# A change to a kernel

A Trainium2 kernel in Tile for eight cores. Each change is traced through the code before it is run; then its result is given, and at the end why.

## The inputs

From the reference program:

~~~python
kernel_name = 'mk_xattn_seq_d1_seqx_r2_03d48e'
~~~

The reference program's inputs, by name, type and shape, before any split over the cores:

~~~text
x: bfloat16 [4, 1024, 1024]
ctx_2048: bfloat16 [4, 1601, 1024]
mask_Bx1xSxS2_ff0: bfloat16 [4, 1, 1024, 1601]
L0_xattn_Wq: bfloat16 [1024, 1024]
L0_xattn_bq: bfloat16 [1024]
L0_xattn_Wk: bfloat16 [1024, 256]
L0_xattn_bk: bfloat16 [256]
L0_xattn_Wv: bfloat16 [1024, 256]
L0_xattn_bv: bfloat16 [256]
L0_xattn_Wo: bfloat16 [1024, 1024]
L0_xattn_bo: bfloat16 [1024]
L0_xattn_gamma: bfloat16 [1024]
L0_xattn_beta: bfloat16 [1024]
~~~

## The kernel

This version passes the check below. Parts that the changes do not touch are left out, as marked.

~~~python
from contextlib import ExitStack
from concourse import bass, mybir
from concourse.libnrt import PhysicalAddress, logical_to_physical_core_id
from concourse.kernels.custom_comms.mesh import tile_mesh_allgather_device
from concourse.masks import make_identity
from concourse.replica_groups import get_dma_mask_from_physical
F32 = mybir.dt.float32
BF16 = mybir.dt.bfloat16
AF = mybir.ActivationFunctionType
ALU = mybir.AluOpType
P = 128
S = 1601
NS = 13
H = 1024
LB = 4
EPS = 1e-6
NARMS = 128
PB = 22
PB2 = 17
SCALE = 32 ** -0.5
# ... lines 21 to 28 left out
def rows(s):
    return min(P, S - s * P)
def kernel(tc, ins, outs):
# ... lines 32 to 35 left out
    wq, wk, wv, wo = (ins["L0_xattn_W" + c] for c in "qkvo")
    bq, bk, bv, bo = (ins["L0_xattn_b" + c] for c in "qkvo")
# ... lines 38 to 41 left out
    with outer:
        const = outer.enter_context(tc.sbuf_pool(name="const", bufs=1))
        late = outer.enter_context(ExitStack())
        ec = es.enter_context
        outer.push(es)
        two = ec(tc.sbuf_pool(name="two", bufs=2))
        four = ec(tc.sbuf_pool(name="four", bufs=4))
        pp = ec(tc.sbuf_pool(name="pp", bufs=PB))
        ps_s = ec(tc.psum_pool(name="ps_s", bufs=3))
        ps_m = ec(tc.psum_pool(name="ps_m", bufs=1))
        x_sb = const.tile([P, LB, H], BF16, name="x_sb")
        wqp = const.tile([P, 2, 8, 4, P], BF16, name="wqp")
        wk_sb = const.tile([P, 8, 256], BF16, name="wk_sb")
        wv_sb = const.tile([P, 8, 256], BF16, name="wv_sb")
        brow = const.tile([10, P], BF16, name="brow")
        bvb = const.tile([P, 256], BF16, name="bvb")
        ctxT = const.tile([P, 8, NS * P], BF16, name="ctxT")
        KT = const.tile([P, 2, NS * P], BF16, name="KT")
# ... lines 60 to 74 stand in the diff
        pp2 = early.enter_context(tc.sbuf_pool(name="pp2", bufs=PB2, side="right"))
        ps2 = ExitStack()
        outer.push(ps2)
        ps_x = [ps2.enter_context(tc.psum_pool(name="ps_x", bufs=1))]
        x_r = x.rearrange("(b p) h -> p b h", p=P)
# ... lines 80 to 82 left out
        wo_r = wo[:, :].rearrange("(k p) n -> p k n", p=P)
# ... lines 84 to 87 left out
        def load_ctx(s):
            t = pp2.tile([P, H], BF16, name="q")
            ctx_nat[s] = t
            n = rows(s)
            ld(out=t[:n, :], in_=ctx[s * P : s * P + n, :])
        def load_mask(lb):
            t = two.tile([P, S], BF16, name="maskn")
            mask_nat[lb] = t
            ld(out=t[:], in_=mask[lb * P : (lb + 1) * P, :])
        def load_x(lb):
            ld(out=x_sb[:, lb, :], in_=x_r[:, lb, :])
        def load_wq(c, i):
            t = pp2.tile([P, H], BF16, name="q")
# ... lines 101 to 117 left out
        ld(out=bvb[:], in_=bv[None, :].to_broadcast([P, 256]))
# ... lines 119 to 121 left out
        load_x(1)
        for i in range(4):
            load_wq(1, i)
        nc.vector.memset(warm[:], 0.0)
        make_identity(nc, ident[:])
# ... lines 127 to 132 stand in the diff
        onat = {}
        flip = [0]
        now = [-1]
        def misc(shape, dt):
            flip[0] ^= 1
            pool = ps_x[0] if ps_x and flip[0] else ps_m
            return pool.tile(shape, dt, name="m")
        def chunks(n, cost, fn):
            return [(cost, lambda i=i: fn(i)) for i in range(n)]
        def warmup(n):
            t = ps_s.tile([P, 2, 512], F32, name="s")
            for i in range(n):
                nc.tensor.matmul(t[:, i % 2, :], warm[:, 0:P], warm[:], start=True, stop=True)
        def bias_item():
            t = misc([P, 10], BF16)
            nc.tensor.transpose(t[:], brow[:], ident[:10, :10])
            nc.vector.tensor_copy(biasc[:], t[:])
        def xt_item(lb, op=nc.vector.tensor_copy):
            def f(i):
                t = misc([P, 8, P], BF16)
                for k in range(8):
                    nc.tensor.transpose(t[:, k, :], x_sb[:, lb, k * P : (k + 1) * P], ident[:])
                xT[lb] = four.tile([P, 8, P], BF16, name="xT")
                op(xT[lb][:], t[:])
            return chunks(1, 1024, f)
        def ct_item(s, op=nc.vector.tensor_copy):
            def f(i):
                n = rows(s)
                t = misc([P, 8, P], BF16)
                src = ctx_nat.pop(s)
                for k in range(8):
                    nc.tensor.transpose(t[:, k, :n], src[:n, k * P : (k + 1) * P], ident[:n, :n])
                op(ctxT[:, :, s * P : s * P + n], t[:, :, :n])
            return chunks(1, 1024, f)
        def q_item(lb, c):
            st = {}
            def f(i):
                if i == 0:
                    st["t"] = misc([P, 4, P], F32)
                t = st["t"]
                for k in (2 * i, 2 * i + 1):
                    for g in range(4):
                        nc.tensor.matmul(t[:, g, :], wqp[:, c, k, g, :], xT[lb][:, k, :], start=(g == 0 and k == 0), stop=(g == 3 and k == 7))
                if i == 3:
                    q = two.tile([P, 4, P], BF16, name="QT", bufs=3)
                    QT[lb, c] = q
                    nc.vector.tensor_tensor(q[:], t[:], biasc[:, 4 * c : 4 * c + 4, None].to_broadcast([P, 4, P]), ALU.add)
            return chunks(4, 1024, f)
        def qg_item(lb, c, g):
            def f(i):
                t = misc([P, P], F32)
                for k in range(8):
                    nc.tensor.matmul(t[:], wqp[:, c, k, g, :], xT[lb][:, k, :], start=k == 0, stop=k == 7)
                if g == 0:
                    QT[lb, c] = two.tile([P, 4, P], BF16, name="QT", bufs=3)
                nc.vector.tensor_scalar(QT[lb, c][:, g, :], t[:], biasc[:, 4 * c + g : 4 * c + g + 1], None, ALU.add)
            return chunks(1, 1024, f)
        def k_item(ss, c):
            st = {}
            def f(i):
                if i == 0:
                    st["t"] = misc([P, 4, P], F32)
                t = st["t"]
                s = ss[i]
                n = rows(s)
                for k in range(8):
                    nc.tensor.matmul(t[:, i, :n], wk_sb[:, k, c * P : (c + 1) * P], ctxT[:, k, s * P : s * P + n], start=(i == 0 and k == 0), stop=(i == len(ss) - 1 and k == 7))
                if i == len(ss) - 1:
                    w = sum(rows(a) for a in ss)
                    nc.vector.tensor_scalar(KT[:, c, ss[0] * P : ss[0] * P + w], t[:].rearrange("p a b -> p (a b)")[:, 0:w], biasc[:, 8 + c : 9 + c], None, ALU.add)
            return chunks(len(ss), 1024, f)
        v_done = {}
        def v_item(ss, c):
            st = {}
            def f(i):
                if i == 0:
                    st["t"] = misc([P, 4, P], F32)
                t = st["t"]
                s = ss[i]
                n = rows(s)
                for k in range(8):
                    nc.tensor.matmul(t[:n, i, :], ctxT[:, k, s * P : s * P + n], wv_sb[:, k, c * P : (c + 1) * P], start=(i == 0 and k == 0), stop=(i == len(ss) - 1 and k == 7))
                if i == len(ss) - 1:
                    m = len(ss)
                    nc.vector.tensor_tensor(
                        V[:n, ss[0] : ss[0] + m, 4 * c : 4 * c + 4, 0:32],
                        t[:n, 0:m, :].rearrange("p a (h d) -> p a h d", h=4),
                        bvb[:n, None, c * P : (c + 1) * P].to_broadcast([n, m, P]).rearrange("p a (h d) -> p a h d", h=4),
                        ALU.add,
                    )
                    v_done.update({(x, c): now[0] for x in ss})
            return chunks(len(ss), 1024, f)
        def m_item(lb, half):
            def f(i):
                if half == 0:
                    emT[lb] = four.tile([P, NS, P], BF16, name="emT")
                ss = list(range(0, 8)) if half == 0 else list(range(8, NS))
                t = misc([P, 8, P], BF16)
                for i, s in enumerate(ss):
                    n = rows(s)
                    nc.tensor.transpose(t[:n, i, :], mask_nat[lb][:, s * P : s * P + n], ident[:])
                if half == 0:
                    nc.scalar.activation(emT[lb][:, 0:8, :], t[:], AF.Exp)
                else:
                    nc.scalar.activation(emT[lb][:, 8:12, :], t[:, 0:4, :], AF.Exp)
                    nc.scalar.activation(emT[lb][:65, 12, :], t[:65, 4, :], AF.Exp)
            return chunks(1, 1024 if half == 0 else 640, f)
        def mask_range(lb, i):
            hf, kind = divmod(i, 3)
            m = mask_nat[lb][:, hf * 801 : min(S, hf * 801 + 801)]
            d = two.tile([P, 801], BF16, name="mscr", bufs=1)[:, 0 : min(801, S - hf * 801)]
            acc = mcnt[:, kind, lb, hf : hf + 1]
            if kind == 0:
                nc.vector.tensor_scalar(d, m, MASK_LO, 0.0, ALU.is_lt, ALU.add, accum_out=acc)
            elif kind == 1:
                nc.vector.tensor_scalar(d, m, MASK_OFF, 0.0, ALU.is_le, ALU.add, accum_out=acc)
            else:
                nc.vector.tensor_scalar(d, m, MASK_HI, 0.0, ALU.is_gt, ALU.add, accum_out=acc)
# ... lines 251 to 305 stand in the diff
        stt = {}
# ... lines 307 to 329 stand in the diff
        def op_item(lb, hf):
            st = {}
            cs = slice(hf * 512, hf * 512 + 512)
            def f(i):
                if i == 0:
                    st["t"] = misc([P, 512], F32)
                t = st["t"]
                for k in (2 * i, 2 * i + 1):
                    nc.tensor.matmul(t[:], oT[lb][:, k, :], L["wo"][:, k, cs], start=k == 0, stop=k == 7)
                if i == 3:
                    if hf == 0:
                        stt[lb] = two.tile([P, 2, 6], F32, name="stt")
# ... lines 342 to 373 stand in the diff
                sb = fe(tc.sbuf_pool(name="f_sb", bufs=2))
                psa = fe(tc.psum_pool(name="f_psa", bufs=4))
                psb = fe(tc.psum_pool(name="f_psb", bufs=2))
                fe(tc.manual_schedule())
                mine = nc.dram_tensor("f_mine", [LB * P, H], BF16)
                every = nc.dram_tensor("f_every", [8 * LB * P, H], BF16)
                for lb in range(LB):
                    mk = sb.tile([P, S], BF16, name="mk")
                    nc.sync.dma_start(out=mk[:], in_=mask[lb * P : (lb + 1) * P, :])
                    t = psa.tile([P, 8, P], BF16, name="pa")
                    for k in range(8):
                        nc.tensor.transpose(t[:, k, :], x_sb[:, lb, k * P : (k + 1) * P], ident[:])
                    xt = sb.tile([P, 8, P], BF16, name="xt")
                    nc.vector.tensor_copy(xt[:], t[:])
                    on = sb.tile([P, 32, 32], BF16, name="on")
                    for c in range(2):
# ... lines 390 to 394 left out
                        nc.vector.tensor_tensor(q[:], t[:], biasc[:, 4 * c : 4 * c + 4, None].to_broadcast([P, 4, P]), ALU.add)
                        for j in range(4):
                            for g in range(4):
                                r = slice(32 * j, 32 * j + 32)
                                sc = sb.tile([P, S], F32, name="sc")
                                for s0 in range(0, S, 512):
                                    n = min(512, S - s0)
                                    t = psa.tile([P, 512], F32, name="pa")
                                    nc.tensor.matmul(t[:, :n], q[r, g, :], KT[r, c, s0 : s0 + n], start=True, stop=True)
                                    nc.vector.scalar_tensor_tensor(sc[:, s0 : s0 + n], t[:, :n], SCALE, mk[:, s0 : s0 + n], ALU.mult, ALU.add)
                                top = sb.tile([P, 1], F32, name="top")
                                nc.vector.tensor_reduce(top[:], sc[:], mybir.AxisListType.X, ALU.max, negate=True)
                                pr = sb.tile([P, S], BF16, name="pr")
                                nc.scalar.activation(pr[:], sc[:], AF.Exp, bias=top[:])
                                pT = sb.tile([P, NS, P], BF16, name="pT")
                                for ss in (range(0, 8), range(8, NS)):
                                    t = psa.tile([P, 8, P], BF16, name="pa")
                                    for i, s in enumerate(ss):
                                        n = rows(s)
                                        nc.tensor.transpose(t[:n, i, :], pr[:, s * P : s * P + n], ident[:])
                                        nc.vector.tensor_copy(pT[:n, s, :], t[:n, i, :])
                                a = psb.tile([P, 33], F32, name="pb")
                                for s in range(NS):
                                    n = rows(s)
                                    nc.tensor.matmul(a[:], pT[:n, s, :], V[:n, s, 4 * c + j, 0:33], start=s == 0, stop=s == NS - 1)
                                rz = sb.tile([P, 1], F32, name="rz")
                                nc.vector.reciprocal(rz[:], a[:, 32:33])
                                nc.vector.tensor_scalar(on[:, 16 * c + 4 * j + g, :], a[:, 0:32], rz[:], None, ALU.mult)
                    t = psa.tile([P, 8, P], BF16, name="pa")
                    for k in range(8):
                        nc.tensor.transpose(t[:, k, :], on[:].rearrange("p h d -> p (h d)")[:, k * P : (k + 1) * P], ident[:])
                    ot = sb.tile([P, 8, P], BF16, name="ot")
                    nc.vector.tensor_copy(ot[:], t[:])
                    y = sb.tile([P, H], F32, name="y")
                    st = sb.tile([P, 2, 6], F32, name="st")
                    nc.vector.tensor_tensor(y[:], x_sb[:, lb, :], L["bo"][:], ALU.add)
                    for hf in range(2):
                        cs = slice(hf * 512, hf * 512 + 512)
                        t = psa.tile([P, 512], F32, name="pa")
                        for k in range(8):
                            nc.tensor.matmul(t[:], ot[:, k, :], L["wo"][:, k, cs], start=k == 0, stop=k == 7)
                        nc.vector.tensor_tensor(y[:, cs], t[:], y[:, cs], ALU.add)
                        nc.vector.bn_stats(st[:, hf, :], y[:, cs])
                    mv = sb.tile([P, 2], F32, name="mv")
                    nc.vector.bn_aggr(mv[:], st[:].rearrange("p a b -> p (a b)"))
                    rs = sb.tile([P, 1], F32, name="rs")
                    nc.vector.tensor_scalar(rs[:], mv[:, 1:2], EPS, None, ALU.add)
                    nc.gpsimd.tensor_tensor(rs[:], rs[:], mhalf[:], ALU.pow)
                    nc.vector.scalar_tensor_tensor(y[:], y[:], mv[:, 0:1], L["ga"][:], ALU.subtract, ALU.mult)
                    ob = sb.tile([P, H], BF16, name="ob")
                    nc.vector.scalar_tensor_tensor(ob[:], y[:], rs[:, 0:1], L["be"][:], ALU.mult, ALU.add)
# ... lines 446 to 472 stand in the diff
            g.tensor_scalar(okm[:, n : 2 * n], z, RZ_HI, None, ALU.is_le)
            g.tensor_copy(okm[:, 2 * n : 2 * n + 4 * LB], mok[:].rearrange("p a b c -> p (a b c)"))
            ok = const.tile([P, 1], F32, name="ok")
            nc.vector.tensor_reduce(ok[:], okm[:], mybir.AxisListType.X, ALU.min)
            okb = const.tile([P, 1], BF16, name="okb")
            g.tensor_copy(okb[:], ok[:])
            t = ps_m.tile([1, 1], F32, name="m")
# ... lines 480 to 488 stand in the diff
            nc.gpsimd.tensor_scalar(bad[:], low[:], float(P), None, ALU.is_lt)
            return bad
        def run(item):
            for _, f in item:
                f()
        warmup(10)
        bias_item()
        run(ct_item(0))
        run(k_item([0], 0))
        run(xt_item(0))
        for k in range(8):
# ... lines 500 to 518 stand in the diff
                add(t, t + 1, qg_item(1, 0, (5, 6, 8, 9).index(t)))
            if t in (3, 7, 10):
                add(t, 99, v_item([(3, 7, 10).index(t)], 0))
        add(11, 12, m_item(1, 0))
        add(11, 13, m_item(1, 1))
        for ss in ((3, 4), (5, 6), (7, 8), (9, 10), (11,), (12,)):
            add(11, 99, v_item(ss, 0))
        add(16, 23, xt_item(2))
        add(17, 24, q_item(2, 0))
        add(22, 25, m_item(2, 0))
        add(22, 26, m_item(2, 1))
        quads = [(0, 1, 2, 3), (4, 5, 6, 7), (8, 9, 10, 11), (12,)]
        add(26, 40, k_item(quads[0], 1))
        add(27, 36, xt_item(3))
        add(27, 37, q_item(3, 0))
        add(27, 40, k_item(quads[1], 1))
        add(34, 38, m_item(3, 0))
        add(34, 39, m_item(3, 1))
        add(28, 45, k_item(quads[2], 1))
        add(28, 48, k_item(quads[3], 1))
        add(36, 50, q_item(0, 1))
# ... lines 540 to 561 stand in the diff
        for s in range(9, NS):
            at(s - 8, load_ctx, s)
        for i in range(6):
            at(12 + i, mask_range, 0, i)
        at(4, load_mask, 1)
        for i in range(8):
            at(14 + i, perm_wq, 1, i, nc.vector.tensor_copy)
        at(12, load_x, 2)
        at(12, load_x, 3)
        for i in range(6):
            at(21 + i, mask_range, 1, i)
        at(18, load_mask, 2)
        for i in range(6):
            at(31 + i, mask_range, 2, i)
        at(28, load_mask, 3)
# ... lines 577 to 590 stand in the diff
                if not av_pool:
                    ps2.close()
                    ps_x.clear()
                    av_pool.append(ec(tc.psum_pool(name="ps_a", bufs=1)))
                av_chunk(*av.pop(0))
                used += 264
                n -= 1
            while av7 and n > 0 and not work and av_ready(av7[0], t):
                av_chunk(*av7.pop(0))
                used += 264
                n -= 1
            return used
        def step_work(t, budget):
            now[0] = t
# ... lines 605 to 612 stand in the diff
                e, d, item, ready = work[0]
                late_ = any(w[1] <= t for w in work)
                if not late_ and (e > t or left < 512 or (ready and not ready()) or ended >= (3 if ps_x else 1)):
                    break
                c, f = item.pop(0)
                f()
                left -= c
                if not item:
                    work.pop(0)
                    ended += 1
            if left > 264:
                run_av(t, int(left // 264))
# ... lines 625 to 631 stand in the diff
                        av_chunk(*av.pop(0))
                else:
                    run(work.pop(0)[2])
        for t in range(NT):
# ... lines 636 to 639 left out
            if t > 0:
                mult(t - 1, 1)
            step_work(t, 2200)
            if t + 1 < NT:
# ... lines 644 to 689 stand in the diff
        unsafe = nc.values_load(bad[0:1, 0:1], min_val=0, max_val=1, skip_runtime_bounds_check_because="the comparison yields 0 or 1")
        with tc.If(unsafe != 0):
            true_max_path()
~~~

## The check

Each version is built for the chip and then run in the instruction-level simulator with its race detector on. The run must end, and the outputs must be finite and agree with the reference within bounds. A version can fail by a data race, a semaphore race, a deadlock, NaN or inf, wrong values, a read of memory that it has not written, or a refusal by the build. The simulator fills memory that was never written with NaN and refuses most reads of bytes that still belong to an earlier tile. Tile gives a tile its slot at its first write; tiles of one tag take their slots in the order in which the code first writes them, while other ready work may be reordered; a deadlock over slots is found when the kernel is built.

## Change 1, to the kernel above

~~~diff
--- before.py
+++ after.py
@@ -60,15 +60,18 @@
         V = const.tile([P, NS, 8, 34], BF16, name="V")
         biasc = const.tile([P, 10], F32, name="biasc")
         mhalf = const.tile([P, 1], F32, name="mhalf")
-        rzall = const.tile([P, LB, 32], F32, name="rzall")
+        epst = const.tile([P, 1], F32, name="epst")
+        rzall = const.tile([P, LB + 1, 32], F32, name="rzall")
         mok = const.tile([P, 2, LB, 2], F32, name="mok")
         mcnt = const.tile([P, 3, LB, 2], F32, name="mcnt")
         ones = const.tile([P, 1], BF16, name="ones")
         warm = const.tile([P, 512], BF16, name="warm")
         flags = const.tile([1, 8, 16], F32, name="flags")
         ident = const.tile([P, P], BF16, name="ident")
-        recv = [nc.dram_tensor(f"recv{lb}", [8, P, H], BF16) for lb in range(LB)]
-        cc = ec(tc.collective(replica_groups=[list(range(8))], shared_outs=[r[:] for r in recv] + [flags[:]], sems=LB + 1))
+        blocks = [(0, P), (P, P), (2 * P, P), (3 * P, 64), (3 * P + 64, 64)]
+        NB = len(blocks)
+        recv = [nc.dram_tensor(f"recv{i}", [8, n, H], BF16) for i, (_, n) in enumerate(blocks)]
+        cc = ec(tc.collective(replica_groups=[list(range(8))], shared_outs=[r[:] for r in recv] + [flags[:]], sems=NB + 7))
         ec(tc.manual_schedule())
         early = ExitStack()
         outer.push(early)
@@ -127,6 +130,8 @@
         nc.vector.memset(V[:, :, :, 32:33], 1.0)
         nc.vector.memset(mhalf[:], -0.5)
         nc.vector.memset(ones[:], 1.0)
+        nc.vector.memset(rzall[:], 1.0)
+        nc.vector.memset(epst[:], EPS)
         xT = {}
         QT = {}
         emT = {}
@@ -251,55 +256,83 @@
         def mask_ok():
             nc.vector.tensor_tensor(mok[:, 0], mcnt[:, 0], mcnt[:, 1], ALU.is_equal)
             nc.vector.tensor_scalar(mok[:, 1], mcnt[:, 2], 0.0, None, ALU.is_equal)
-        phases = [(0, 0), (1, 0), (2, 0), (3, 0), (0, 1), (1, 1), (2, 1), (3, 1)]
-        steps = [(lb, c, s) for lb, c in phases for s in range(NS)]
+        phases = [(0, 0, 0, P), (1, 0, 0, P), (2, 0, 0, P), (3, 0, 0, P), (0, 1, 0, P), (1, 1, 0, P), (2, 1, 0, P), (3, 1, 0, 64), (3, 1, 64, 64)]
+        steps = []
+        for ph, (lb, c, l0, nl) in enumerate(phases):
+            w = P // nl
+            for s0 in range(0, NS, w):
+                steps.append((ph, tuple(range(s0, min(NS, s0 + w)))))
         NT = len(steps)
+        first = [min(t for t in range(NT) if steps[t][0] == ph) for ph in range(len(phases))]
         s_ps = {}
         p_sb = {}
         def scores(t):
-            lb, c, s = steps[t]
-            n = rows(s)
+            ph, ss = steps[t]
+            lb, c, l0, nl = phases[ph]
             tl = [ps_s.tile([P, 2, 512], F32, name="s") for _ in range(2)]
-            for j in range(4):
-                r = slice(32 * j, 32 * j + 32)
-                nc.tensor.matmul(tl[j // 2][:n, j % 2, :], KT[r, c, s * P : s * P + n], QT[lb, c][r].rearrange("p g l -> p (g l)"), start=True, stop=True)
+            for i, s in enumerate(ss):
+                n = rows(s)
+                for j in range(4):
+                    r = slice(32 * j, 32 * j + 32)
+                    q = QT[lb, c][r, :, l0 : l0 + nl]
+                    o = tl[j // 2][:n, j % 2, i * 4 * nl : (i + 1) * 4 * nl]
+                    if nl == P:
+                        q = q.rearrange("p g l -> p (g l)")
+                    else:
+                        o = o.rearrange("p (g l) -> p g l", g=4)
+                    nc.tensor.matmul(o, KT[r, c, s * P : s * P + n], q, start=i == 0, stop=i == len(ss) - 1)
             s_ps[t] = tl
         def expo(t, h):
-            lb, c, s = steps[t]
-            n = rows(s)
+            ph, ss = steps[t]
+            nl = phases[ph][3]
+            n = rows(ss[0])
+            w = len(ss) * 4 * nl
             pool = pp2 if (t < NS and h == 1) else pp
-            p = pool.tile([P, 8, P], BF16, name="q" if pool is pp2 else "p")
+            p = pool.tile([P, 2, 512], BF16, name="q" if pool is pp2 else "p")
             p_sb[t, h] = p
-            nc.scalar.activation(p[:n].rearrange("p a l -> p (a l)"), s_ps[t][h][:n].rearrange("p a l -> p (a l)"), AF.Exp, scale=SCALE)
+            if w == 512:
+                nc.scalar.activation(p[:n].rearrange("p a l -> p (a l)"), s_ps[t][h][:n].rearrange("p a l -> p (a l)"), AF.Exp, scale=SCALE)
+            else:
+                nc.scalar.activation(p[:n, :, 0:w], s_ps[t][h][:n, :, 0:w], AF.Exp, scale=SCALE)
         def on_pool(t, h):
-            return h == 1 and t < NT - 6 and (t < 13 or t % 2 == 1)
+            return h == 1 and t < NT - 8 and (t < 13 or t % 2 == 1)
         def mult(t, h):
-            lb, c, s = steps[t]
-            n = rows(s)
+            ph, ss = steps[t]
+            lb, c, l0, nl = phases[ph]
             p = p_sb[t, h]
             eng = nc.gpsimd if on_pool(t, h) else nc.vector
-            eng.tensor_tensor(p[:n], p[:n], emT[lb][:n, s, None, :].to_broadcast([n, 8, P]), ALU.mult)
+            n = rows(ss[0])
+            if nl == P:
+                v = p[:n].rearrange("p a (g l) -> p (a g) l", l=P)
+                eng.tensor_tensor(v, v, emT[lb][:n, ss[0], None, :].to_broadcast([n, 8, P]), ALU.mult)
+            else:
+                for i, s in enumerate(ss):
+                    v = p[:n, :, i * 256 : i * 256 + 256].rearrange("p a (g l) -> p a g l", g=4)
+                    eng.tensor_tensor(v, v, emT[lb][:n, s, None, None, l0 : l0 + nl].to_broadcast([n, 2, 4, nl]), ALU.mult)
         av_ps = {}
         av_done = {}
-        def av_chunk(ph, h, s):
-            lb, c = phases[ph]
-            t = ph * NS + s
-            n = rows(s)
-            if s == 0:
-                pool = ps_m if (ph == 7 and h == 1) else av_pool[0]
+        def av_chunk(ph, h, t):
+            lb, c, l0, nl = phases[ph]
+            ss = steps[t][1]
+            if t == first[ph]:
+                pool = ps_m if (ph == 8 and h == 1) else av_pool[0]
                 av_ps[ph, h] = pool.tile([P, 8, 33], F32, name="m")
             a = av_ps[ph, h]
             p = p_sb.pop((t, h))
-            for i in range(8):
-                kv = 4 * c + 2 * h + i // 4
-                nc.tensor.matmul(a[:, i, :], p[:n, i, :], V[:n, s, kv, 0:33], start=(s == 0 and i == 0), stop=(s == NS - 1 and i == 7))
-            if s == NS - 1:
-                if lb not in onat:
-                    onat[lb] = four.tile([P, 32, 32], BF16, name="onat")
+            for si, s in enumerate(ss):
+                n = rows(s)
+                for i in range(8):
+                    kv = 4 * c + 2 * h + i // 4
+                    o = si * 4 * nl + (i % 4) * nl
+                    nc.tensor.matmul(a[:nl, i, :], p[:n, i // 4, o : o + nl], V[:n, s, kv, 0:33], start=(s == 0 and i == 0), stop=(s == NS - 1 and i == 7))
+            if ss[-1] == NS - 1:
+                key = lb if nl == P or c == 0 else (lb, l0)
+                if key not in onat:
+                    onat[key] = four.tile([P, 32, 32], BF16, name="onat") if nl == P else L["two"].tile([64, 32, 32], BF16, name="onh")
                 h0 = 16 * c + 8 * h
-                rz = rzall[:, lb, h0 : h0 + 8, None]
-                nc.vector.reciprocal(rz, a[:, :, 32:33])
-                nc.vector.tensor_tensor(onat[lb][:, h0 : h0 + 8, :], a[:, :, 0:32], rz.to_broadcast([P, 8, 32]), ALU.mult)
+                rz = rzall[:nl, lb + (l0 > 0), h0 : h0 + 8, None]
+                nc.vector.reciprocal(rz, a[:nl, :, 32:33])
+                nc.vector.tensor_tensor(onat[key][:, h0 : h0 + 8, :], a[:nl, :, 0:32], rz.to_broadcast([nl, 8, 32]), ALU.mult)
                 av_done[ph, h] = now[0]
         oT = {}
         yt = {}
@@ -307,23 +340,24 @@
         L = {}
         def open_late():
             early.close()
-            lp = late.enter_context(tc.sbuf_pool(name="late", bufs=1, side="right"))
+            L["one"] = lp = late.enter_context(tc.sbuf_pool(name="late", bufs=1, side="right"))
             L["two"] = late.enter_context(tc.sbuf_pool(name="late2", bufs=2, side="right"))
             for nm, shape in (("wo", [P, 8, H]), ("bo", [P, H]), ("ga", [P, H]), ("be", [P, H])):
                 L[nm] = lp.tile(shape, BF16, name="l_" + nm)
             ld(out=L["wo"][:], in_=wo_r)
             for nm, src in (("bo", bo), ("ga", gamma), ("be", beta)):
                 ld(out=L[nm][:], in_=src[None, :].to_broadcast([P, H]))
-        def ot_part(lb, k0, k1, pool, op):
-            if lb not in oT:
-                oT[lb] = L["two"].tile([P, 8, P], BF16, name="oT")
+        def ot_part(key, k0, k1, pool, op):
+            n = 64 if isinstance(key, tuple) else P
+            if key not in oT:
+                oT[key] = L["two"].tile([P, 8, P], BF16, name="oT", bufs=3)
             t = pool()
-            o = onat[lb][:].rearrange("p h d -> p (h d)")
+            o = onat[key][:].rearrange("p h d -> p (h d)")
             for k in range(k0, k1):
-                nc.tensor.transpose(t[:, k - k0, :], o[:, k * P : (k + 1) * P], ident[:])
-            op(oT[lb][:, k0:k1, :], t[:, 0 : k1 - k0, :])
-        def ot_item(lb, k0, k1):
-            return chunks(1, 128 * (k1 - k0), lambda i: ot_part(lb, k0, k1, lambda: misc([P, 8, P], BF16), nc.vector.tensor_copy))
+                nc.tensor.transpose(t[:, k - k0, :n], o[:, k * P : (k + 1) * P], ident[:n, :n])
+            op(oT[key][:, k0:k1, :n], t[:, 0 : k1 - k0, :n])
+        def ot_item(key, k0, k1):
+            return chunks(1, 128 * (k1 - k0), lambda i: ot_part(key, k0, k1, lambda: misc([P, 8, P], BF16), nc.vector.tensor_copy))
         def xb_pre(lb):
             yt[lb] = two.tile([P, H], F32, name="yt", bufs=1)
             nc.gpsimd.tensor_tensor(yt[lb][:], x_sb[:, lb, :], L["bo"][:], ALU.add)
@@ -342,32 +376,103 @@
                     nc.vector.tensor_tensor(yt[lb][:, cs], t[:], yt[lb][:, cs], ALU.add)
                     nc.vector.bn_stats(stt[lb][:, hf, :], yt[lb][:, cs])
                     if hf == 1:
-                        finish(lb)
+                        finish(lb, lb, P)
             return chunks(4, 1024, f)
-        def moments(lb):
+        yc = {}
+        def pre_item(hf):
+            lb = LB - 1
+            st = {}
+            cs = slice(hf * 512, hf * 512 + 512)
+            def f(i):
+                if i == 0:
+                    st["t"] = misc([P, 512], F32)
+                t = st["t"]
+                if i == 0:
+                    nc.tensor.matmul(t[:], ident[:], x_sb[:, lb, cs], start=True, stop=False)
+                    nc.tensor.matmul(t[:], ident[:], L["bo"][:, cs], start=False, stop=False)
+                else:
+                    for k in (2 * i - 2, 2 * i - 1):
+                        nc.tensor.matmul(t[:], oT[lb][:, k, :], L["wo"][:, k, cs], start=False, stop=k == 3)
+                if i == 2:
+                    if hf == 0:
+                        yc["hi"] = L["one"].tile([P, H], BF16, name="ychi")
+                        yc["lo"] = L["one"].tile([P, H], BF16, name="yclo")
+                    nc.vector.tensor_copy(yc["hi"][:, cs], t[:])
+                    nc.vector.tensor_tensor(yc["lo"][:, cs], t[:], yc["hi"][:, cs], ALU.subtract)
+            return chunks(3, 1024, f)
+        def yc_add(o, l0, hf):
+            cs = slice(hf * 512, hf * 512 + 512)
+            nc.tensor.matmul(o, ident[:, l0 : l0 + 64], yc["hi"][:, cs], start=True, stop=False)
+            nc.tensor.matmul(o, ident[:, l0 : l0 + 64], yc["lo"][:, cs], start=False, stop=False)
+        def oph_item(l0, hf):
+            key = (LB - 1, l0)
+            st = {}
+            cs = slice(hf * 512, hf * 512 + 512)
+            def f(i):
+                if i == 0:
+                    st["t"] = misc([P, 512], F32)
+                    yc_add(st["t"][:64], l0, hf)
+                    return
+                t = st["t"]
+                for k in (2 * i + 2, 2 * i + 3):
+                    nc.tensor.matmul(t[:64], oT[key][:, k, 0:64], L["wo"][:, k, cs], start=False, stop=k == 7)
+                if i == 2:
+                    if hf == 0:
+                        stt[key] = two.tile([P, 2, 6], F32, name="stt")
+                        yt[key] = two.tile([P, H], F32, name="yt", bufs=1)
+                    nc.vector.tensor_copy(yt[key][:64, cs], t[:64])
+                    nc.vector.bn_stats(stt[key][:64, hf, :], yt[key][:64, cs])
+                    if hf == 1:
+                        finish(key, LB - 1, 64)
+            return chunks(3, 1024, f)
+        def moments(key, n):
             mv = two.tile([P, 2], F32, name="mv")
-            nc.vector.bn_aggr(mv[:], stt[lb][:].rearrange("p a b -> p (a b)"))
+            nc.vector.bn_aggr(mv[:n], stt[key][:n].rearrange("p a b -> p (a b)"))
             ve = two.tile([P, 1], F32, name="ve")
-            nc.vector.tensor_scalar(ve[:], mv[:, 1:2], EPS, None, ALU.add)
+            nc.vector.tensor_scalar(ve[:n], mv[:n, 1:2], EPS, None, ALU.add)
             rs = two.tile([P, 1], F32, name="rs")
-            nc.gpsimd.tensor_tensor(rs[:], ve[:], mhalf[:], ALU.pow)
+            nc.gpsimd.tensor_tensor(rs[:n], ve[:n], mhalf[:n], ALU.pow)
             return mv, rs
         dveq = []
-        def finish(lb):
-            y = yt[lb]
+        def finish(key, blk, n):
+            y = yt[key]
             ob = L["two"].tile([P, H], BF16, name="ob")
             st = {}
             def mom():
-                st["m"] = moments(lb)
+                st["m"] = moments(key, n)
             def center(cs):
-                nc.vector.scalar_tensor_tensor(y[:, cs], y[:, cs], st["m"][0][:, 0:1], L["ga"][:, cs], ALU.subtract, ALU.mult)
+                nc.vector.scalar_tensor_tensor(y[:n, cs], y[:n, cs], st["m"][0][:n, 0:1], L["ga"][:n, cs], ALU.subtract, ALU.mult)
             def shift(cs):
-                nc.vector.scalar_tensor_tensor(ob[:, cs], y[:, cs], st["m"][1][:, 0:1], L["be"][:, cs], ALU.mult, ALU.add)
+                nc.vector.scalar_tensor_tensor(ob[:n, cs], y[:n, cs], st["m"][1][:n, 0:1], L["be"][:n, cs], ALU.mult, ALU.add)
             dveq.append(mom)
             for f in (center, shift):
                 for cs in (slice(0, 512), slice(512, 1024)):
                     dveq.append(lambda f=f, cs=cs: f(cs))
-            dveq.append(lambda: gather(lb, ob))
+            dveq.append(lambda: gather(blk, ob))
+        def gather(blk, ob):
+            r0, n = blocks[blk]
+            last = blk == NB - 1
+            for arm in tc.SwitchCoreId([mybir.EngineType.Pool, mybir.EngineType.SP], n=NARMS):
+                rank = arm.logical % 8
+                first_id = arm.logical - rank
+                phys = [logical_to_physical_core_id(first_id + r, arm.node_id_4, trn_type="TRN2") for r in range(8)]
+                masks = [get_dma_mask_from_physical(phys[r], phys[0]) for r in range(8)]
+                if rank == 0:
+                    nc.sync.dma_start(out=out[0, r0 : r0 + n, :], in_=ob[:n])
+                    if blk == 0:
+                        cc.wait_entry_barrier(synchronizes=[recv[blk][:]])
+                    if not last:
+                        total = sum(bin(m).count("1") for m in masks[1:])
+                        cc.wait_inc(cc.sems[blk], total, acquire=[recv[blk][:]])
+                    for r in range(1, 8):
+                        if last:
+                            cc.wait_inc(cc.sems[blk + r - 1], bin(masks[r]).count("1"), acquire=[recv[blk][r]])
+                        b = (r % 2) * 512 + r0
+                        nc.sync.dma_start(out=out[r // 2, b : b + n, :], in_=recv[blk][r])
+                else:
+                    to = PhysicalAddress.from_phys(phys[0])
+                    sem = cc.sems[blk + rank - 1 if last else blk]
+                    cc.remote_dma(recv[blk][rank], ob[:n], remote_sem=sem, pid=to.pnc, routing_id=to.rid, dma_engine_mask=masks[rank])
         def true_max_path():
             with ExitStack() as fs:
                 fe = fs.enter_context
@@ -446,27 +551,9 @@
                     nc.sync.dma_start(out=mine[lb * P : (lb + 1) * P, :], in_=ob[:])
                 tile_mesh_allgather_device(tc, every[:], mine[:], replica_groups=[list(range(8))])
                 nc.sync.dma_start(out=out[:, :, :].rearrange("b l h -> (b l) h"), in_=every[:])
-        def gather(lb, ob):
-            nc.sync.dma_start(out=out[0, lb * P : (lb + 1) * P, :], in_=ob[:])
-            got = cc.sems[lb]
-            for arm in tc.SwitchCoreId([mybir.EngineType.Pool, mybir.EngineType.SP], n=NARMS):
-                rank = arm.logical % 8
-                first = arm.logical - rank
-                phys = [logical_to_physical_core_id(first + r, arm.node_id_4, trn_type="TRN2") for r in range(8)]
-                masks = [get_dma_mask_from_physical(phys[r], phys[0]) for r in range(8)]
-                if rank == 0:
-                    if lb == 0:
-                        cc.wait_entry_barrier(synchronizes=[recv[lb][:]])
-                    total = sum(bin(m).count("1") for m in masks[1:])
-                    cc.wait_inc(got, total, acquire=[recv[lb][:]])
-                    for r in range(1, 8):
-                        nc.sync.dma_start(out=out[r // 2, (r % 2) * 512 + lb * P : (r % 2) * 512 + (lb + 1) * P, :], in_=recv[lb][r])
-                else:
-                    to = PhysicalAddress.from_phys(phys[0])
-                    cc.remote_dma(recv[lb][rank], ob[:], remote_sem=got, pid=to.pnc, routing_id=to.rid, dma_engine_mask=masks[rank])
         def send_flag():
             z = rzall[:].rearrange("p a h -> p (a h)")
-            n = LB * 32
+            n = (LB + 1) * 32
             okm = two.tile([P, 2 * n + 4 * LB], F32, name="yt", bufs=1)
             g = nc.gpsimd
             g.tensor_scalar(okm[:, 0:n], z, RZ_LO, None, ALU.is_ge)
@@ -480,9 +567,9 @@
             nc.tensor.matmul(t[:], okb[:], ones[:], start=True, stop=True)
             mine = const.tile([1, 16], F32, name="mine")
             nc.scalar.copy(mine[:], t[:].to_broadcast([1, 16]))
-            cc.remote_dma_broadcast_einops(flags[:], mine[:], remote_sem=cc.sems[LB], repeat="R p f -> S p R f")
+            cc.remote_dma_broadcast_einops(flags[:], mine[:], remote_sem=cc.sems[NB + 6], repeat="R p f -> S p R f")
         def recv_flag():
-            cc.wait_inc(cc.sems[LB], 16, acquire=[flags[:]])
+            cc.wait_inc(cc.sems[NB + 6], 16, acquire=[flags[:]])
             low = const.tile([1, 1], F32, name="low")
             nc.vector.tensor_reduce(low[:], flags[:, :, 0], mybir.AxisListType.X, ALU.min)
             bad = const.tile([1, 1], mybir.dt.int32, name="bad")
@@ -500,19 +587,16 @@
             perm_wq(0, k, nc.vector.tensor_copy if k % 2 == 0 else nc.scalar.copy)
         run(q_item(0, 0))
         scores(0)
-        run(ct_item(1))
-        run(k_item([1], 0))
-        run(m_item(0, 0))
-        run(ct_item(2))
         work = []
         def add(e, d, item, ready=None):
             work.append([e, d, item, ready])
+        add(0, 0, ct_item(1))
+        add(0, 0, k_item([1], 0))
+        add(0, 0, ct_item(2))
         for t in range(11):
             add(t, t, k_item([t + 2], 0))
             if t + 3 < NS:
                 add(t, t, ct_item(t + 3))
-            if t == 0:
-                add(0, 0, m_item(0, 1))
             if t == 4:
                 add(t, t + 1, xt_item(1))
             if t in (5, 6, 8, 9):
@@ -540,22 +624,30 @@
         for q4 in quads:
             add(36, 62, v_item(q4, 1))
         add(54, 63, q_item(1, 1))
-        for lb in range(3):
-            r = lambda lb=lb: av_done.get((4 + lb, 1), 999) < now[0]
-            if lb < 2:
-                add(60 + 13 * lb, 76 + 13 * lb, q_item(2 + lb, 1))
-            add(65 + 13 * lb, 999, ot_item(lb, 0, 8), r)
-            add(65 + 13 * lb, 999, op_item(lb, 0), r)
-            add(65 + 13 * lb, 999, op_item(lb, 1), r)
-        add(80, 999, ot_item(3, 0, 4))
+        def done(ph):
+            return lambda: av_done.get((ph, 1), 999) < now[0]
+        add(60, 76, q_item(2, 1))
+        add(65, 999, ot_item(0, 0, 8), done(4))
+        add(65, 999, op_item(0, 0), done(4))
+        add(65, 999, op_item(0, 1), done(4))
+        add(73, 89, q_item(3, 1))
+        add(74, 999, ot_item(3, 0, 4))
+        add(74, 999, pre_item(0))
+        add(74, 999, pre_item(1))
+        for ph, lb in ((5, 1), (6, 2)):
+            add(first[ph + 1], 999, ot_item(lb, 0, 8), done(ph))
+            add(first[ph + 1], 999, op_item(lb, 0), done(ph))
+            add(first[ph + 1], 999, op_item(lb, 1), done(ph))
+        add(first[8], 999, ot_item((3, 0), 4, 8), done(7))
+        add(first[8], 999, oph_item(0, 0), lambda: done(7)() and not dveq)
+        add(first[8], 999, oph_item(0, 1), done(7))
         av = []
-        for ph in range(7):
+        av7 = []
+        for ph in range(9):
             for h in range(2):
-                for s in range(NS):
-                    av.append((ph, h, s))
-        for s in range(NS):
-            av.append((7, 0, s))
-        av7 = [(7, 1, s) for s in range(NS)]
+                for t in range(NT):
+                    if steps[t][0] == ph:
+                        (av7 if (ph, h) == (8, 1) else av).append((ph, h, t))
         side = {}
         def at(t, f, *a):
             side.setdefault(t, []).append((f, a))
@@ -577,14 +669,18 @@
         for i in range(6):
             at(44 + i, mask_range, 3, i)
         at(51, mask_ok)
-        for lb in range(3):
-            at(63 + 13 * lb, xb_pre, lb)
+        for t, lb in ((63, 0), (77, 1), (90, 2)):
+            at(t, xb_pre, lb)
         av_pool = []
         AV_START = 12
+        def v_ok(a, t):
+            return v_done.get((steps[a[2]][1][-1], phases[a[0]][1]), 999) < t
         def av_ready(a, t):
-            ph, h, s = a
-            lag = 4 if on_pool(ph * NS + s, h) else 3
-            return t >= AV_START and ph * NS + s + lag <= t and v_done.get((s, phases[ph][1]), 999) < t and (s > 0 or max(av_done.values(), default=-1) < t)
+            ph, h, ta = a
+            lag = 4 if on_pool(ta, h) else 3
+            if t >= NT - 6:
+                lag = 2
+            return t >= AV_START and ta + lag <= t and v_ok(a, t) and (ta != first[ph] or (ph == 8 and h == 1) or max(av_done.values(), default=-1) < t)
         def run_av(t, n):
             used = 0
             while av and n > 0 and av_ready(av[0], t):
@@ -605,8 +701,9 @@
             for f, a in side.get(t, ()):
                 f(*a)
             ended = 0
-            if dveq:
-                dveq.pop(0)()
+            for _ in range(2 if t >= first[7] else 1):
+                if dveq:
+                    dveq.pop(0)()
             backlog = len(p_sb)
             left = budget - run_av(t, 2 if backlog < 18 else 3 if backlog < 26 else 4)
             while work:
@@ -625,7 +722,7 @@
         def p_room(t, h):
             cap = PB - 1
             while sum(1 for k in p_sb if not (k[0] < NS and k[1] == 1)) >= cap and not (t < NS and h == 1):
-                if av and (av[0][2], phases[av[0][0]][1]) in v_done:
+                if av and v_ok(av[0], 998):
                     if not av_pool:
                         run_av(t, 1)
                     else:
@@ -644,46 +741,59 @@
                 scores(t + 1)
             p_room(t, 1)
             expo(t, 1)
+            if t == 0:
+                run(m_item(0, 0))
+                run(m_item(0, 1))
             mult(t, 0)
         mult(NT - 1, 1)
         lb = LB - 1
-        while work:
-            run(work.pop(0)[2])
-        while dveq:
-            dveq.pop(0)()
+        key = (lb, 64)
+        while work or dveq:
+            while dveq:
+                dveq.pop(0)()
+            if work:
+                run(work.pop(0)[2])
+        sq = two.tile([P, 1], F32, name="sq")
+        nc.scalar.activation(sq[:], epst[:], AF.Sqrt)
+        yp = ps_s.tile([P, 2, 512], F32, name="s")
+        for hf in range(2):
+            yc_add(yp[:64, hf, :], 64, hf)
         while av:
             av_chunk(*av.pop(0))
-        yp = ps_s.tile([P, 2, 512], F32, name="s")
-        for hf in range(2):
-            cs = slice(hf * 512, hf * 512 + 512)
-            nc.tensor.matmul(yp[:, hf, :], ident[:], x_sb[:, lb, cs], start=True, stop=False)
-            nc.tensor.matmul(yp[:, hf, :], ident[:], L["bo"][:, cs], start=False, stop=False)
-            for k in range(4):
-                nc.tensor.matmul(yp[:, hf, :], oT[lb][:, k, :], L["wo"][:, k, cs], start=False, stop=False)
         while av7:
             av_chunk(*av7.pop(0))
         fresh = lambda: ps_s.tile([P, 8, P], BF16, name="s")
-        ot_part(lb, 4, 6, fresh, nc.scalar.copy)
-        for hf in range(2):
-            for k in (4, 5):
-                nc.tensor.matmul(yp[:, hf, :], oT[lb][:, k, :], L["wo"][:, k, hf * 512 : hf * 512 + 512], start=False, stop=False)
-        ot_part(lb, 6, 8, fresh, nc.scalar.copy)
-        stt[lb] = two.tile([P, 2, 6], F32, name="stt")
-        for hf in range(2):
-            for k in (6, 7):
-                nc.tensor.matmul(yp[:, hf, :], oT[lb][:, k, :], L["wo"][:, k, hf * 512 : hf * 512 + 512], start=False, stop=k == 7)
-            nc.vector.bn_stats(stt[lb][:, hf, :], yp[:, hf, :])
-        mv, rs = moments(lb)
+        stt[key] = two.tile([P, 2, 6], F32, name="stt")
+        for k0 in (4, 6):
+            ot_part(key, k0, k0 + 2, fresh, nc.scalar.copy)
+            for hf in range(2):
+                for k in (k0, k0 + 1):
+                    nc.tensor.matmul(yp[:64, hf, :], oT[key][:, k, 0:64], L["wo"][:, k, hf * 512 : hf * 512 + 512], start=False, stop=k == 7)
+                if k0 == 6:
+                    nc.vector.bn_stats(stt[key][:64, hf, :], yp[:64, hf, :])
+        mv = two.tile([P, 2], F32, name="mv")
+        nc.vector.bn_aggr(mv[:64], stt[key][:64].rearrange("p a b -> p (a b)"))
+        sd = two.tile([P, 1], F32, name="sd")
+        nc.scalar.activation(sd[:64], mv[:64, 1:2], AF.Sqrt, bias=epst[:64])
+        rs = two.tile([P, 1], F32, name="rs")
+        nc.vector.reciprocal(rs[:64], sd[:64])
+        nm = two.tile([P, 1], F32, name="nm")
+        nc.vector.scalar_tensor_tensor(nm[:64], mv[:64, 0:1], -1.0, rs[:64], ALU.mult, ALU.mult)
         ob = L["two"].tile([P, H], BF16, name="ob")
-        nm = two.tile([P, 1], F32, name="nm")
-        nc.vector.scalar_tensor_tensor(nm[:], mv[:, 0:1], -1.0, rs[:], ALU.mult, ALU.mult)
-        nn = two.tile([P, H], F32, name="yt", bufs=1)
-        nc.scalar.activation(nn[:, 512:1024], yp[:, 1, :], AF.Identity, scale=rs[:, 0:1], bias=nm[:, 0:1])
-        nc.vector.scalar_tensor_tensor(nn[:, 0:512], yp[:, 0, :], mv[:, 0:1], L["ga"][:, 0:512], ALU.subtract, ALU.mult)
-        nc.vector.scalar_tensor_tensor(ob[:, 0:512], nn[:, 0:512], rs[:, 0:1], L["be"][:, 0:512], ALU.mult, ALU.add)
-        nc.vector.tensor_tensor(nn[:, 512:1024], nn[:, 512:1024], L["ga"][:, 512:1024], ALU.mult)
-        nc.vector.tensor_tensor(ob[:, 512:1024], nn[:, 512:1024], L["be"][:, 512:1024], ALU.add)
-        gather(lb, ob)
+        nn = L["two"].tile([P, H], BF16, name="oT", bufs=3)
+        y = two.tile([P, H], F32, name="yt", bufs=1)
+        A, B, C = slice(0, 448), slice(448, 768), slice(768, 1024)
+        yf = yp[:64].rearrange("p a b -> p (a b)")
+        nc.scalar.activation(nn[:64, C], yf[:, C], AF.Identity, scale=rs[:64, 0:1], bias=nm[:64, 0:1])
+        nc.scalar.activation(nn[:64, 512:768], yf[:, 512:768], AF.Identity, scale=rs[:64, 0:1], bias=nm[:64, 0:1])
+        nc.scalar.activation(nn[:64, 448:512], yf[:, 448:512], AF.Identity, scale=rs[:64, 0:1], bias=nm[:64, 0:1])
+        nc.gpsimd.tensor_tensor(nn[:64, C], nn[:64, C], L["ga"][:64, C], ALU.mult)
+        nc.gpsimd.tensor_tensor(ob[:64, C], nn[:64, C], L["be"][:64, C], ALU.add)
+        nc.vector.scalar_tensor_tensor(y[:64, A], yf[:, A], mv[:64, 0:1], L["ga"][:64, A], ALU.subtract, ALU.mult)
+        nc.vector.scalar_tensor_tensor(ob[:64, A], y[:64, A], rs[:64, 0:1], L["be"][:64, A], ALU.mult, ALU.add)
+        nc.vector.tensor_tensor(nn[:64, B], nn[:64, B], L["ga"][:64, B], ALU.mult)
+        nc.vector.tensor_tensor(ob[:64, B], nn[:64, B], L["be"][:64, B], ALU.add)
+        gather(NB - 1, ob)
         send_flag()
         bad = recv_flag()
         es.close()
~~~

### Trace

**Step 1, the hunks in order.**
- Constants: adds `epst`, grows `rzall` to LB+1 rows, splits block 3 into two 64-row blocks, makes five `recv` buffers and `sems=NB+7` = 12.
- Memsets: `rzall` to 1.0, `epst` to EPS.
- Phases: `(3,1)` becomes two 64-column phases of paired s. `scores`, `expo`, `mult` and `av_chunk` are re-indexed. `onat` gains half keys, tag `onh`.
- `ot_part` takes 64-row keys, and tag `oT` has 3 buffers.
- `pre_item`, `yc_add` and `oph_item` are new. `moments` and `finish` take a row count, `gather` a block index.
- Flag: n = 160, semaphore index NB+6.
- Start: ct/k items move into `work`, and `m_item(0,*)` moves after `expo(0,1)`.
- Schedule: work list, `xb_pre` at 63, 77, 90, `av_ready`, two `dveq` pops per step from `first[7]`.
- Tail: 64 rows, Sqrt plus reciprocal, columns split over three engines.

**Step 2, step table.** Phases 0 to 6 take 13 steps each, so `first[7]` = 91. Phase 7 has s groups (0,1), (2,3), …, (10,11), (12): 7 steps, 91 to 97. Phase 8 is 98 to 104, and NT = 105. Every pair has 128 rows in both members; s=12 stands alone with 65. `n = rows(ss[0])` therefore holds for each pair.

**Step 3, does the second score matmul destroy the first?** For j=0, i=0 writes columns 0:256 of a bank with `start=True`; i=1 writes 256:512 with `start=False`. The Trainium skill's PSUM page says the start clears bits over the whole bank and quadrants, and a later write overwrites where a bit is clear. Columns are disjoint and rows equal, so both halves survive. The four j, which are different row tiles, go to four separate banks: `tl[j // 2]`, `j % 2`. At s=12 only 0:256 is written, and `expo` reads `0:w` with w = 256. Nothing unwritten is read.

**Step 4, layout through AV.** Scores put (j%2, i, g, l) at column `i*256 + g*64 + l`. `mult` views `i*256 : i*256+256` as [n,2,4,64] against `emT[lb][:n, s, …, l0:l0+nl]`. `av_chunk` reads `p[:n, i//4, si*256 + (i%4)*64 …]`. With i=5, si=1 that is a=1, column 320, which is g=1 of the second s. The index agrees. For nl=128, `(i%4)*128` is the old layout. Start occurs only at s=0, i=0 and stop at s=12, i=7.

**Step 5, rows of `onat`, `rzall`.** Phase 3 fills `onat[3]` heads 0:16. Phases 7 and 8 fill heads 16:32 of `onat[(3,0)]` and `onat[(3,64)]`. `ot_part(key,4,8)` reads columns 512:1024, heads 16:32 exactly. `ot_item(3,0,4)` reads heads 0:16. `rzall` row 3 on partitions 64:128, heads 16:32, and row 4 outside partitions 0:64 of heads 16:32, hold the new memset's 1.0. `RZ_LO` and `RZ_HI` stand in left-out lines; failing them would only select the exact path.

**Step 6, output projection.** `pre_item` sums x, bo and k 0..3 with one start, then keeps hi and lo. `yc_add` uses `ident[:, l0:l0+64]`, so row m receives row l0+m. `oph_item` adds k 4,5 then 6,7, stopping at 7. The tail does the same into two banks of `yp[:64]`. The sum is complete.

**Step 7, could work reach `onat[(3,0)]` before it exists?** The tail runs `work` before `av`. Simulating: (6,1) can start about 94 and ends near 96. (7,0) needs ta=97 with lag 2 at t=99. (7,1) starts at 100 with two chunks, while op(2,1) ends; at 101 two more run and the head is blocked on `done(7)`, leaving about 1672//264 = 6 chunks, which finishes it. Step 104 is still free. Slack is small but positive.

**Step 8, is there a cycle over `yt` (one buffer)?** `xb_pre(1)` on GpSimd needs `yt[0]` released, which needs the pow of `moments` earlier on GpSimd's queue. (4,1) completes near 69; ot at 70, op(0,0) 71–72, op(0,1) 73–74, so `mom` pops at 75, before 77. For block 1: (5,0) ends at 80, (5,1) at 83, ot at 84, op to 88, `mom` at 89, before 90. That is one step of slack. The remaining center and shift run on VectorE and do not need the blocked queue. `yt[(3,0)]` is guarded by `not dveq`; the tail's `y` follows the drain `while work or dveq`.

**Step 9, `oT` with 3 buffers.** First writes run 0, 3, 1, 2, (3,0), (3,64), nn. The fourth reuses 0, read out by op(0,*); the fifth reuses 3, read out by `pre_item(1)`; the sixth 1; nn takes 2. Each reader stands earlier in the FIFO `work`. `ob` and `onh` have two buffers and two live tiles at most.

**Step 10, space.** Left side, padded: const about 76832, two 15776, four 29696, pp 45056, together 167360. Late: 16384 + 6144 + 4096 + 6144 + 4096 + 4096 = 40960. Total 208320, against about 212,800 usable. It fits by about 4,500, unless left-out lines hold further tiles.

**Step 11, semaphores.** Blocks 0..3 use 0..3; block 4 uses 4 + rank − 1 = 4..10; the flag uses 11. Each last-block wait has a single sender with `bin(masks[r]).count("1")`. `recv[blk][r]` is acquired before its copy. Output rows r0 = 384 and 448 of 64 tile the block. The own-row DMA now runs only on rank 0; other ranks' outputs were never complete through this path.

**Step 12, start.** At t=0 deadlines of 0 force ct1, k1, ct2 and the added k2, ct3 before `scores(1)`. `m_item(0,*)` writes `emT[0]` before `mult(0,0)`.

**Step 13, tail operands.** GpSimd touches only `nn`, `ob`, `ga`, `be`, all SBUF. ScalarE reads 448:512 of bank 0 and VectorE 0:448 of the same bank; Tile serializes same-bank engines. `epst` is memset before use as bias. `nn` columns B and C are all written (448:512, 512:768, 768:1024) before the multiplies. `ob` is covered by A, B, C.

**Step 14, weighing.** No fault is found. The riskiest new access is `xb_pre(2)` at 90, closed by the moment pop at 89 that the work order gives; next is the tail's read of `onat[(3,0)]`, closed by (7,1) ending near 102. The forecast is a pass, with a slot deadlock as the main residual risk.

Verdict before the run: it passes the check (chance of passing: 77 in 100).

### Result

The version passed the check.

## Why change 1 passed

A near version deadlocked:

~~~text
concourse.bass_interp.DeadlockException: Deadlock detected!
Tile m_5168 (needed by I-5169, InstMatmult from kernel.py::405) is waiting for a slot of tag 'm' (without tag= or offset=, a tile's tag is its name) of pool 'ps_m' (bufs=1); all of that tag's slots are held by m_5122.
Tile yt_5161 (needed by I-5162, InstTensorCopy from kernel.py::423) is waiting for a slot of tag 'yt' (without tag= or offset=, a tile's tag is its name) of pool 'two' (bufs=1); all of that tag's slots are held by yt_4162.
If the tiles on a line above must be live at the same time, raise bufs= for their tag or give some of them another tag.
[cut]
~~~

From that version to this one:

~~~diff
--- before.py
+++ after.py
@@ -640,5 +640,5 @@
             add(first[ph + 1], 999, op_item(lb, 1), done(ph))
         add(first[8], 999, ot_item((3, 0), 4, 8), done(7))
-        add(first[8], 999, oph_item(0, 0), done(7))
+        add(first[8], 999, oph_item(0, 0), lambda: done(7)() and not dveq)
         add(first[8], 999, oph_item(0, 1), done(7))
         av = []
@@ -702,6 +702,7 @@
                 f(*a)
             ended = 0
-            if dveq:
-                dveq.pop(0)()
+            for _ in range(2 if t >= first[7] else 1):
+                if dveq:
+                    dveq.pop(0)()
             backlog = len(p_sb)
             left = budget - run_av(t, 2 if backlog < 18 else 3 if backlog < 26 else 4)
@@ -748,8 +749,9 @@
         lb = LB - 1
         key = (lb, 64)
-        while work:
-            run(work.pop(0)[2])
-        while dveq:
-            dveq.pop(0)()
+        while work or dveq:
+            while dveq:
+                dveq.pop(0)()
+            if work:
+                run(work.pop(0)[2])
         sq = two.tile([P, 1], F32, name="sq")
         nc.scalar.activation(sq[:], epst[:], AF.Sqrt)
~~~

The tightest place is the tag `yt` in pool `two`, created with `bufs=1`. Block 2's `yt[2]` is still to be read by the `center` and `shift` closures that `finish` puts in `dveq`. They become VectorE instructions only when popped. `oph_item(0, 0)` claims the same slot through `yt[key] = two.tile(...)`, first written by `nc.vector.tensor_copy(yt[key][:64, cs], t[:64])`.

If that copy is emitted while closures remain, it waits for readers that come behind it on its own in-order queue. The near version's message reports such a wait: `yt_5161`, needed by an `InstTensorCopy`, waits on `yt_4162`. The copy is also the evacuation of the PSUM tile, so a later matmul's `m_5168` waits on `m_5122`, likely that same `t`.

Here `lambda: done(7)() and not dveq` keeps the item back inside the loop. In the tail, where `ready` is not consulted, `while dveq: dveq.pop(0)()` runs before every `run(work.pop(0)[2])`. The second hunk, two pops per step from `first[7]`, only empties the queue sooner. `p_room` can also run an item without asking `ready`, but only when `av` is empty or `v_ok` fails for its head. Which route the near version took is not printed.

The deciding rule, from the code, the message and the in-order VectorE queue the Trainium skill states: with one slot under `tc.manual_schedule()`, every reader of the old tile on the engine of the new tile's first write must be emitted before that write.

On a chip. No chip run of this version is shown, and a pass in the simulator leaves that open.

The trace in hindsight. Step 8 decided it: it names `not dveq` and the drain `while work or dveq`, two of the three changes that part this version from the deadlocked one; the third is the double pop that step 1 lists. It credits the drain only to the tail's `y`, though the drain also protects `oph_item` when that item falls into the tail. Step 14 ranked `xb_pre(2)` and the tail's read of `onat[(3,0)]` as the risks and did not list this reuse.

Recounts agree: NT = 105, `first[7]` = 91, semaphores 4 to 10 plus 11, and 208320 bytes, about 4,500 under the usable 212,800 or so. The step timings in steps 7 and 8 are hand estimates. Step 5 left `RZ_LO` and `RZ_HI` open, and step 10 allowed for unseen tiles; the pass settles the build's space and slots.

To carry over. When a deferred-work queue holds the last readers of a single-buffered tile and a change adds another tile of that tag, check every route that can emit the new first write, the final drain included, for a guard that empties the queue first.
